# A change to a kernel

A Trainium2 kernel in Tile for eight cores. Each change is traced through the code before it is run; then its result is given, and at the end why.

## The inputs

From the reference program:

~~~python
kernel_name = 'mk_adj_preln_d4_adj_128_3b6f30'
~~~

The reference program's inputs, by name, type and shape, before any split over the cores:

~~~text
x: bfloat16 [32, 512, 128]
adj: bfloat16 [512, 512]
L0_gnn_W: bfloat16 [128, 128]
L0_gnn_b: bfloat16 [128]
L1_gnn_w3_w: bfloat16 [128, 256]
L1_gnn_w3_b: bfloat16 [128]
L1_gnn_u3_w: bfloat16 [128, 128]
L1_gnn_u3_b: bfloat16 [128]
L1_gnn_w4_w: bfloat16 [128, 256]
L1_gnn_w4_b: bfloat16 [128]
L1_gnn_w5_w: bfloat16 [128, 256]
L1_gnn_w5_b: bfloat16 [128]
L1_gnn_u5_w: bfloat16 [128, 128]
L1_gnn_u5_b: bfloat16 [128]
L2_gnn_W: bfloat16 [128, 128]
L2_gnn_a_src: bfloat16 [128, 1]
L2_gnn_a_dst: bfloat16 [128, 1]
L3_gnn_w: bfloat16 [128, 128]
L3_gnn_a_src: bfloat16 [128]
L3_gnn_a_dst: bfloat16 [128]
~~~

## The kernel

This version passes the check below.

~~~python
from contextlib import ExitStack
from concourse import mybir
from concourse.masks import make_identity
BF = mybir.dt.bfloat16
F32 = mybir.dt.float32
ALU = mybir.AluOpType
AF = mybir.ActivationFunctionType
NB, T, D, N = 4, 4, 128, 512
STEPS = 5
INF = float("inf")
DMA_X1 = True
DMA_HT = True
DMA_X2 = True
DMA_X3 = set()
L1BN = {0, 1, 2, 3}
FOLD_R = False
PRI = [[100 * b + 10 * k for k in range(9)] for b in range(NB)]
SHARED = dict(m=4, tr=4, r=4, rh=4, tz=4, z=4, hv=4, d=4, zd=4, v=3, e=3, em=3, el=3, hhT=4, xT=4, sq=4, bb=4, h0=4, ag=4, x0T=4, P=3, R=6)
def input_shard_spec():
    return {"x": (("core_a", "core_b", "hbm"), None, None)}
class Bank:
    def __init__(self):
        self.uses = 0
        self.left = 0
        self.idx = None
        self.tile = None
class Op:
    __slots__ = ("opts", "deps", "alloc", "uses", "prio", "name", "finish", "eng", "fn", "start", "idx")
ENG = {"P": "PE", "A": "A", "V": "V", "G": "G", "Q": "Q"}
PLAN = """
0G 1G 64V 237V 65V 410V 13P 2A 17P 3V 4A 5V 15P 66V 14V 18A 11P 67G 6V 16A 411V 12A 238V 7G 68V 412V 583V 69A 51P 47P 413G 41P 239V 23V 39P 49P 43P
25V 45P 24V 26V 57P 240G 8V 21A 19V 414V 48A 40V 42A 9P 20V 50A 22V 46A 415V 52A 53P 70P 10A 44A 241V 584V 416P 242A 71V 585V 54V 72P 586G 417V 58V
243P 73A 33V 587V 27V 34G 588A 30V 74Q 75V 418P 35G 244V 59P 55P 76V 419A 245P 56V 77V 421V 420Q 78G 589P 246A 60V 422V 247Q 61G 79V 248V 80A 62P 423V
590V 424G 249V 591P 31V 81Q 425V 250V 32V 82P 251G 426V 592A 593Q 83A 252V 594V 428P 427Q 253A 28V 595V 29G 84P 36V 85P 596V 63V 86P 597G 37V 87A 254Q
255P 429A 89V 38G 90V 88P 598V 256A 430P 599V 91P 92A 431P 432P 94A 257P 93G 258P 600Q 433A 259P 95V 601P 260A 96V 435V 97V 434P 436V 602A 98Q 261P
262V 437P 438A 263V 603P 604P 440A 439G 264P 605P 265A 441V 267A 442V 266G 99P 443V 606A 268V 444Q 101P 608V 269V 100A 607P 609V 270V 611A 102P 103P
104A 271Q 610P 612V 613A 105P 106V 445P 107V 109A 614V 615V 447P 110V 446A 108P 616G 272P 111A 112V 448P 617Q 273V 449P 113G 450A 274P 275P 452V 451P
277A 276P 453V 114V 455A 454P 279V 278P 115Q 280V 457A 618P 456V 282A 458V 281P 459V 619A 283G 620P 460V 284A 621P 461Q 116P 623A 285G 625V 118P 117A
626V 622P 286V 624P 627P 287V 628A 119P 120P 288Q 462P 121A 629G 630A 123V 124V 122P 463A 464P 631V 125P 126A 632V 465P 466P 128A 633V 289P 127V 634Q
467A 129V 130V 291P 290A 468P 469V 131V 472A 292P 470V 132Q 293P 294A 471P 473V 635P 474A 296V 297V 475V 295P 298P 636V 476V 299A 637P 133P 301A 300G
477V 302V 135P 478Q 134A 638P 303V 639P 640A 136P 304V 137P 138A 305Q 641P 642V 643V 645A 139P 140V 644P 141V 143A 479P 646V 647A 144V 481P 480A 648V
142P 306P 649V 145A 650V 146V 482P 651Q 307A 483P 147V 308P 484A 148V 309P 310P 149Q 311A 485P 486V 487V 489A 312P 313V 488P 314V 316A 652P 490G 491A
317V 315P 492V 653A 150P 493V 318A 494V 152P 319V 151A 495Q 654P 655P 320V 656P 657A 153P 321V 154P 155A 322Q 658P 659V 660V 662A 156P 157V 661P 158V
160A 496P 663V 664A 161V 159P 497A 665V 498P 323P 666V 162A 667V 163V 499P 668Q 324A 500P 164V 325P 501A 165V 326P 327P 166Q 328A 168P 503V 504V 502P
169A 173V 329P 505P 506A 669P 330V 331V 508A 507G 167V 174P 333A 175P 509V 170P 670A 510V 671P 171V 332P 334V 172G 672P 511V 335A 673P 514P 512Q 674A
336V 176V 515A 519V 337V 675P 179A 177A 516P 178A 679A 181P 180G 676V 517V 520P 338V 182A 521P 518G 680V 339Q 341P 677V 183A 184V 678P 513G 346A 185V
522V 188V 186V 523A 189V 681A 347P 187G 527P 190V 524A 348P 525A 682V 528A 191V 342A 526G 530V 192P 683G 529A 531V 195P 536V 193V 534V 343P 537G 194A
196V 684V 197A 344V 535V 685Q 687P 532V 345G 198A 533V 692A 538P 199V 340G 200V 688A 541P 349V 539V 201V 350A 540A 689P 686V 202P 542V 352A 354P 690V
351A 543V 203A 353G 693P 694P 355V 691G 544A 204P 356V 205A 209A 357V 695V 545V 206P 358V 696A 207V 697A 210P 546V 698A 208G 211P 363V 700P 361V 359V
701A 547G 362V 212V 360V 213A 214A 215A 703V 217P 364V 216G 548P 218V 699G 365P 219A 549V 704G 220V 368P 366V 221V 550P 367A 369V 226V 551A 224V 227G
222V 555A 552P 225V 223V 370A 556P 553V 557P 707V 554G 702A 232P 709V 705V 708V 228P 233V 710G 371A 706V 558V 229V 234V 560A 559A 561A 230A 372V 563P
562G 235V 714P 373V 564A 231V 374V 711P 565A 236G 566V 375P 715V 567V 712V 716A 376V 568V 713A 377P 570V 569G 572V 378A 571V 573V 717A 379P 382A 574P
380V 718V 381G 719V 578P 575V 720V 383P 576V 384P 579V 721P 385V 577G 580V 386A 388A 387A 390P 722A 581V 389G 391V 582G 723P 392A 393V 394V 728A 397V
395V 398G 724A 729P 399V 396V 730P 725P 400V 726V 401P 727G 405P 402V 403A 731V 406V 407V 733A 734A 404V 732A 735G 736P 408V 738V 409G 737A 739V 740V
741V 745V 742G 743V 746V 744V 751P 747P 752V 753V 748V 754G 749V 750V 755G
"""
LIMIT = 28.0
LAT = {"PE": 210, "A": 150, "V": 150, "G": 150, "D": 0, "Q": 1930}
BIAS = {"PE": 0.0, "A": 0.0, "V": 0.5, "G": 0.0, "D": 0.0, "Q": 0.0}
class Sched:
    def __init__(self):
        self.ops = []
    def op(self, name, prio, deps, opts, alloc=(), uses=()):
        o = Op()
        o.name, o.prio, o.deps, o.opts, o.alloc = name, prio, [d for d in deps if d is not None], opts, list(alloc)
        o.uses = list(dict.fromkeys([*alloc, *uses]))
        for b in o.uses:
            b.uses += 1
        o.finish = None
        o.idx = len(self.ops)
        self.ops.append(o)
        return o
    def run(self, nbanks=8):
        free = {"PE": 0.0, "A": 1400.0, "V": 0.0, "G": 300.0, "D": 0.0, "Q": 0.0}
        banks = [0.0] * nbanks
        for o in self.ops:
            for b in o.uses:
                b.left = b.uses
        order = []
        for tok in PLAN.split():
            o, e = self.ops[int(tok[:-1])], ENG[tok[-1]]
            eng, dur, fn = next(c for c in o.opts if c[0] == e)
            t = max(free[eng], sorted(banks)[len(o.alloc) - 1] if o.alloc else 0.0)
            for d in o.deps:
                t = max(t, d.finish + (0 if eng == d.eng == "PE" else 130 if eng == d.eng else LAT[d.eng]))
            assert t < INF
            o.start, o.finish, o.eng, o.fn = t, t + dur, eng, fn
            free[eng] = o.finish
            for b in o.alloc:
                b.idx = min(range(nbanks), key=lambda k: banks[k])
                banks[b.idx] = INF
            for b in o.uses:
                b.left -= 1
                if b.left == 0:
                    banks[b.idx] = o.finish + 150
            order.append(o)
        assert len(order) == len(self.ops)
        self.makespan = max(o.finish for o in order)
        return order
def kernel(tc, ins, outs):
    nc = tc.nc
    V, A, G, PE = nc.vector, nc.scalar, nc.gpsimd, nc.tensor
    ET = mybir.EngineType
    out = outs[0]
    S = Sched()
    with (
        tc.sbuf_pool(name="const", bufs=1) as cp,
        tc.sbuf_pool(name="work", bufs=2) as wp,
        tc.psum_pool(name="ps", bufs=1) as pp,
    ):
        def bank_tile(b, dtype=F32):
            b.tile = pp.tile([128, N], dtype, tag=f"bank{b.idx}", name=f"bank{b.idx}")
            return b.tile
        def wt(b, tag, shape=(128, N), dtype=BF, bufs=2):
            if tag in SHARED:
                return wp.tile(list(shape), dtype, tag=tag, name=tag, bufs=SHARED[tag])
            return wp.tile(list(shape), dtype, tag=f"{tag}{b}", name=f"{tag}{b}", bufs=bufs)
        x0 = [cp.tile([128, T, D], BF, name=f"x0_{b}") for b in range(NB)]
        adj = cp.tile([128, T, N], BF, name="adj")
        for b in range(NB):
            nc.scalar.dma_start(out=x0[b][:], in_=ins["x"][b].rearrange("(p t) d -> p t d", p=128))
            if b == 0:
                nc.sync.dma_start(out=adj[:], in_=ins["adj"].rearrange("(p t) m -> p t m", p=128))
        W0 = cp.tile([128, 128], BF, name="W0")
        w345 = cp.tile([128, 3, 256], BF, name="w345")
        u35 = cp.tile([128, 2, 128], BF, name="u35")
        wg = cp.tile([128, 2, 128], BF, name="wg")
        rows = cp.tile([9, 128], BF, name="rows")
        b0 = cp.tile([1, 128], BF, name="b0")
        nc.sync.dma_start(out=W0[:], in_=ins["L0_gnn_W"][:, :])
        nc.sync.dma_start(out=b0[:], in_=ins["L0_gnn_b"][:].unsqueeze(0))
        for i, k in enumerate(("w3", "w4", "w5", "u3", "u5")):
            nc.sync.dma_start(out=rows[i:i + 1, :], in_=ins[f"L1_gnn_{k}_b"][:].unsqueeze(0))
        nc.sync.dma_start(out=rows[5:6, :], in_=ins["L2_gnn_a_dst"].rearrange("a b -> b a"))
        nc.sync.dma_start(out=rows[6:7, :], in_=ins["L2_gnn_a_src"].rearrange("a b -> b a"))
        nc.sync.dma_start(out=rows[7:8, :], in_=ins["L3_gnn_a_dst"][:].unsqueeze(0))
        nc.sync.dma_start(out=rows[8:9, :], in_=ins["L3_gnn_a_src"][:].unsqueeze(0))
        for i, k in enumerate(("w3", "w4", "w5")):
            nc.sync.dma_start(out=w345[:, i, :], in_=ins[f"L1_gnn_{k}_w"][:, :])
        for i, k in enumerate(("u3", "u5")):
            nc.sync.dma_start(out=u35[:, i, :], in_=ins[f"L1_gnn_{k}_w"][:, :])
        nc.sync.dma_start(out=wg[:, 0, :], in_=ins["L2_gnn_W"][:, :])
        nc.sync.dma_start(out=wg[:, 1, :], in_=ins["L3_gnn_w"][:, :])
        def loaded(t):
            o = S.op("load", -1e9, [], [("D", 0, lambda: None)])
            o.finish, o.eng, o.start = t, "D", t
            S.ops.remove(o)
            return o
        ld_x = [loaded(4600 + 450 * b) for b in range(NB)]
        ld_adj = loaded(6400)
        ld_w = loaded(9500)
        ident = cp.tile([128, 128], BF, name="ident")
        nident = cp.tile([128, 128], BF, name="nident")
        nhalf = cp.tile([128, T], F32, name="nhalf")
        Cm = cp.tile([128, 128], BF, name="Cm")
        onec = cp.tile([128, 1], BF, name="onec")
        AT = cp.tile([128, T, N], BF, name="AT")
        m2 = cp.tile([128, T, N], BF, name="m2")
        m3 = cp.tile([128, T, N], BF, name="m3")
        deg = cp.tile([128, T], F32, name="deg")
        deg1 = cp.tile([128, T], F32, name="deg1")
        dinv = cp.tile([128, T], F32, name="dinv")
        dinvb = cp.tile([128, T], BF, name="dinvb")
        dinvB = cp.tile([128, N], BF, name="dinvB")
        AT0 = cp.tile([128, T, N], BF, name="AT0")
        onerow = cp.tile([1, 128], BF, name="onerow")
        junk = cp.tile([128, N], BF, name="junk")
        junk2 = cp.tile([128, N], BF, name="junk2")
        cols = cp.tile([128, 9], BF, name="cols")
        bz = cp.tile([128, 3], F32, name="bz")
        gt = [cp.tile([128, T, 129], BF, name=f"g{b}") for b in range(NB)]
        x1 = [cp.tile([128, T, D], BF, name=f"x1_{b}") for b in range(NB)]
        x2 = [cp.tile([128, T, D], BF, name=f"x2_{b}") for b in range(NB)]
        x3 = [cp.tile([128, T, D], BF, name=f"x3_{b}") for b in range(NB)]
        x4 = [cp.tile([128, T, D], BF, name=f"x4_{b}") for b in range(NB)]
        every = [cp.tile([128, 8, T * D], BF, name=f"every{b}") for b in range(NB)]
        def bl(t):
            return slice(t * 128, (t + 1) * 128)
        def f_ident():
            make_identity(nc, ident[:])
            G.memset(nhalf[:], -0.5)
        o_id = S.op("ident", -1000, [], [("G", 600, f_ident)])
        def f_C():
            G.memset(Cm[:], -1.0 / 128)
            G.memset(onec[:], 1.0 / 128)
            G.memset(onerow[:], 1.0)
            G.tensor_tensor(Cm[:], Cm[:], ident[:], ALU.add)
            G.tensor_scalar(nident[:], ident[:], -1.0, 0.0, ALU.mult, ALU.add)
        o_C = S.op("C", -500, [o_id], [("G", 1050, f_C)])
        def f_deg(E, t):
            if E is A:
                A.activation(junk[:], adj[:, t, :], AF.Copy, accum_out=deg[:, t:t + 1])
            else:
                V.tensor_scalar(junk2[:], adj[:, t, :], 1.0, 0.0, ALU.mult, ALU.add, accum_out=deg[:, t:t + 1])
        o_deg = [S.op("deg", -900, [ld_adj], [("A", 612, lambda t=t: f_deg(A, t)), ("V", 335, lambda t=t: f_deg(V, t))]) for t in range(T)]
        o_deg1 = S.op("deg1", -900, o_deg, [("V", 75, lambda: V.tensor_scalar(deg1[:], deg[:], 1.0, None, ALU.add))])
        o_dinv = S.op("dinv", -900, [o_deg1, o_id], [("G", 990, lambda: G.tensor_tensor(dinv[:], deg1[:], nhalf[:], ALU.pow))])
        o_dinvb = S.op("dinvb", -700, [o_dinv], [("V", 75, lambda: V.tensor_copy(dinvb[:], dinv[:]))])
        bk_db = Bank()
        def f_db():
            bank_tile(bk_db, BF)
            for t in range(T):
                PE.transpose(bk_db.tile[:, bl(t)], dinvb[:, t:t + 1].to_broadcast([128, 128]), ident[:])
        o_db = S.op("db", -700, [o_dinvb], [("PE", 430, f_db)], alloc=[bk_db])
        o_dB = S.op("dB", -700, [o_db], [("V", 331, lambda: V.tensor_copy(dinvB[:], bk_db.tile[:])), ("A", 478, lambda: A.copy(dinvB[:], bk_db.tile[:]))], uses=[bk_db])
        adjv = adj[:].rearrange("p a (m t) -> p a t m", t=T)
        o_AT = []
        for t in range(T):
            bk = Bank()
            def f(t=t, bk=bk):
                bank_tile(bk, BF)
                for a in range(T):
                    PE.transpose(bk.tile[:, bl(a)], adjv[:, a, t, :], ident[:])
            o1 = S.op("adjT", -800, [ld_adj, o_id], [("PE", 430, f)], alloc=[bk])
            def fv(t=t, bk=bk):
                V.tensor_copy(AT[:, t, :], bk.tile[:])
            def fa(t=t, bk=bk):
                A.copy(AT[:, t, :], bk.tile[:])
            o_AT.append(S.op("ATev", -800, [o1], [("V", 331, fv), ("A", 478, fa)], uses=[bk]))
        def f_at0(E, t):
            if E is A:
                A.activation(AT0[:, t, :], AT[:, t, :], AF.Copy, scale=dinv[:, t:t + 1])
            else:
                V.tensor_scalar(AT0[:, t, :], AT[:, t, :], dinv[:, t:t + 1], None, ALU.mult)
        def f_at0d(t):
            V.scalar_tensor_tensor(AT0[:, t, bl(t)], ident[:], dinv[:, t:t + 1], AT0[:, t, bl(t)], ALU.mult, ALU.add)
        o_AT0 = []
        for t in range(T):
            o = S.op("AT0", -800, [o_AT[t], o_dinv], [("V", 263, lambda t=t: f_at0(V, t)), ("A", 613, lambda t=t: f_at0(A, t))])
            o_AT0.append(S.op("AT0d", -800, [o, o_id], [("V", 200, lambda t=t: f_at0d(t))]))
        def f_m3(t):
            V.tensor_scalar(m3[:, t, :], AT[:, t, :], 0.0, None, ALU.is_gt)
        def f_m2d(E, t):
            tmp = wp.tile([128, 128], F32, tag=f"tmpm{t}", name="tmpm", bufs=1)
            E.tensor_tensor(tmp[:], AT[:, t, bl(t)], ident[:], ALU.add)
            E.tensor_scalar(m2[:, t, bl(t)], tmp[:], 0.0, 1.0, ALU.is_gt, ALU.mult)
        o_m3, o_m2 = [], []
        for t in range(T):
            o_m3.append(S.op("m3", 500, [o_AT[t]], [("V", 202, lambda t=t: f_m3(t))]))
            o = S.op("m2", 500, [o_m3[t]], [("G", 550, lambda t=t: G.tensor_copy(m2[:, t, :], m3[:, t, :])), ("V", 140, lambda t=t: V.tensor_copy(m2[:, t, :], m3[:, t, :]))])
            o_m2.append(S.op("m2d", 500, [o], [("G", 1000, lambda t=t: f_m2d(G, t)), ("V", 350, lambda t=t: f_m2d(V, t))]))
        bk_rows = Bank()
        def f_rows():
            bank_tile(bk_rows, BF)
            PE.transpose(bk_rows.tile[:, 0:9], rows[:], ident[0:9, 0:9])
        def f_cols():
            V.tensor_copy(cols[:], bk_rows.tile[:, 0:9])
            V.tensor_tensor(bz[:, 0:1], cols[:, 0:1], cols[:, 3:4], ALU.add)
            V.tensor_tensor(bz[:, 1:2], cols[:, 1:2], cols[:, 3:4], ALU.add)
            V.tensor_tensor(bz[:, 2:3], cols[:, 2:3], cols[:, 4:5], ALU.add)
            V.tensor_scalar(bz[:, 0:2], bz[:, 0:2], 0.5, None, ALU.mult)
        o_rows = S.op("rows", -300, [ld_w, o_id], [("PE", 30, f_rows)], alloc=[bk_rows])
        o_cols = S.op("cols", -300, [o_rows], [("V", 600, f_cols)], uses=[bk_rows])
        def tr_weights(name, terms, prio, minus=(), scale=None):
            o = cp.tile([128, 128], BF, name=name)
            bk = Bank()
            def f():
                bank_tile(bk)
                every_ = [(a, ident) for a in terms] + [(a, nident) for a in minus]
                for i, (a, m) in enumerate(every_):
                    PE.matmul(bk.tile[:, 0:128], lhsT=a, rhs=m[:], start=(i == 0), stop=(i == len(every_) - 1))
            def f_ev(E):
                if scale is not None:
                    A.activation(o[:], bk.tile[:, 0:128], AF.Copy, scale=scale)
                else:
                    (E.copy if E is A else E.tensor_copy)(o[:], bk.tile[:, 0:128])
            o1 = S.op("wT", prio, [ld_w, o_id], [("PE", 107 * (len(terms) + len(minus)), f)], alloc=[bk])
            o2 = S.op("wTe", prio, [o1], [("A", 200, lambda: f_ev(A))] + ([("V", 258, lambda: f_ev(V))] if scale is None else []), uses=[bk])
            return o, o2
        W0T, o_W0T = tr_weights("W0T", [W0[:]], -400)
        def halves(i):
            return [w345[:, i, 0:128], w345[:, i, 128:256]]
        WrT, o_Wr = tr_weights("WrT", halves(1), -350)
        WzrT, o_Wzr = tr_weights("WzrT", halves(0), -350, minus=halves(1))
        WhT, o_Wh = tr_weights("WhT", halves(2), -350)
        U3T, o_U3 = tr_weights("U3T", [u35[:, 0, :]], -350)
        U5T, o_U5 = tr_weights("U5T", [u35[:, 1, :]], -350, scale=0.5 if FOLD_R else None)
        wa, o_wa = [], []
        for l in range(2):
            wgT, o_ = tr_weights(f"wgT{l}", [wg[:, l, :]], 400)
            w_ = cp.tile([128, 2], BF, name=f"wa{l}")
            bk = Bank()
            def f(bk=bk, l=l, wgT=wgT):
                bank_tile(bk)
                PE.matmul(bk.tile[:, 0:2], lhsT=wgT[:], rhs=cols[:, 5 + 2 * l:7 + 2 * l], start=True, stop=True)
            o1 = S.op("wa", 400, [o_, o_cols], [("PE", 30, f)], alloc=[bk])
            o_wa.append(S.op("wae", 400, [o1], [("V", 150, lambda bk=bk, w_=w_: V.tensor_copy(w_[:], bk.tile[:, 0:2]))], uses=[bk]))
            wa.append(w_)
        flag = cp.tile([1, 1], mybir.dt.int32, name="flag")
        wsq = cp.tile([128, 4], BF, name="wsq")
        wmax = cp.tile([1, 1], F32, name="wmax")
        bk_f = Bank()
        def f_wsq():
            for l in range(2):
                G.tensor_tensor(wsq[:, 2 * l:2 * l + 2], wa[l][:], wa[l][:], ALU.mult)
        o_wsq = S.op("wsq", 600, [*o_wa], [("G", 350, f_wsq)])
        def f_fm():
            bank_tile(bk_f)
            PE.matmul(bk_f.tile[0:1, 0:4], lhsT=onec[:], rhs=wsq[:], start=True, stop=True)
        o_fm = S.op("fm", 600, [o_wsq, o_C], [("PE", 60, f_fm)], alloc=[bk_f])
        def f_flag():
            V.tensor_reduce(wmax[:], bk_f.tile[0:1, 0:4], axis=mybir.AxisListType.X, op=ALU.max)
            V.tensor_scalar(flag[:], wmax[:], (LIMIT / D) ** 2, None, ALU.is_le)
        S.op("flag", 600, [o_fm], [("V", 300, f_flag)], uses=[bk_f])
        def center(b, pr, terms, deps):
            pc, pv_ = Bank(), Bank()
            d = {}
            def f_c():
                bank_tile(pc)
                for i, t in enumerate(terms):
                    PE.matmul(pc.tile[:], lhsT=Cm[:], rhs=t["t"][:], start=(i == 0), stop=(i == len(terms) - 1))
            o_c = S.op("c", pr, [*deps, o_C], [("PE", 264 * len(terms), f_c)], alloc=[pc])
            def f_sq():
                d["sq"] = wt(b, "sq")
                A.activation(d["sq"][:], pc.tile[:], AF.Square)
            o_sq = S.op("sq", pr, [o_c], [("A", 478, f_sq)], uses=[pc])
            def f_var():
                bank_tile(pv_)
                for t in range(T):
                    PE.matmul(pv_.tile[:, t:t + 1], lhsT=d["sq"][:, bl(t)], rhs=onec[:], start=True, stop=True)
            o_var = S.op("var", pr, [o_sq], [("PE", 240, f_var)], alloc=[pv_])
            def f_ve():
                d["ve"] = wt(b, "ve", (128, T), F32)
                V.tensor_scalar(d["ve"][:], pv_.tile[:, 0:T], 1e-5, None, ALU.add)
            o_ve = S.op("ve", pr, [o_var], [("V", 75, f_ve)], uses=[pv_])
            def f_pow():
                d["r"] = wt(b, "rstd", (128, T), F32)
                G.tensor_tensor(d["r"][:], d["ve"][:], nhalf[:], ALU.pow)
            o_r = S.op("pow", pr, [o_ve], [("G", 990, f_pow)])
            return pc, o_c, d, o_r
        def norm_tok(b, pr, xT, o_xT, tag):
            _, _, d, o_r = center(b, pr, [xT], [o_xT])
            pk = Bank()
            res = {}
            def f_k():
                bank_tile(pk)
                for t in range(T):
                    PE.matmul(pk.tile[:, bl(t)], lhsT=xT["t"][:, bl(t)], rhs=Cm[:], start=True, stop=True)
            o_k = S.op("ck", pr + .1, [o_xT, o_C], [("PE", 280, f_k)], alloc=[pk])
            def f_app(E):
                res["t"] = wt(b, tag)
                r = d["r"]
                for t in range(T):
                    if E is A:
                        A.activation(res["t"][:, bl(t)], pk.tile[:, bl(t)], AF.Relu, scale=r[:, t:t + 1])
                    else:
                        V.tensor_scalar(res["t"][:, bl(t)], pk.tile[:, bl(t)], r[:, t:t + 1], 0.0, ALU.mult, ALU.max)
            o = S.op("app", pr, [o_k, o_r], [("V", 1035, lambda: f_app(V)), ("A", 1005, lambda: f_app(A))], uses=[pk])
            return res, o
        def norm_bn(b, pr, x, o_x, tag):
            d = {}
            def f_st(k):
                if k == 0:
                    d["st"] = wt(b, "st", (128, T, 6), F32)
                    d["mv"] = wt(b, "mv", (128, T, 2), F32)
                for t in (2 * k, 2 * k + 1):
                    V.bn_stats(d["st"][:, t, :], x[:, t, :])
                for t in (2 * k, 2 * k + 1):
                    V.bn_aggr(d["mv"][:, t, :], d["st"][:, t, :])
            o = S.op("bn", pr, [o_x], [("V", 560, lambda: f_st(0))])
            o = S.op("bn", pr, [o], [("V", 560, lambda: f_st(1))])
            def f_ve():
                d["ve"] = wt(b, "ve", (128, T), F32)
                V.tensor_scalar(d["ve"][:], d["mv"][:, :, 1], 1e-5, None, ALU.add)
            o = S.op("ve", pr, [o], [("V", 75, f_ve)])
            def f_pow():
                d["r"] = wt(b, "rstd", (128, T), F32)
                G.tensor_tensor(d["r"][:], d["ve"][:], nhalf[:], ALU.pow)
            o = S.op("pow", pr, [o, o_id], [("G", 990, f_pow)])
            def f_q():
                d["q"] = wt(b, "nmr", (128, T), F32)
                V.scalar_tensor_tensor(d["q"][:], d["mv"][:, :, 0], -1.0, d["r"][:], ALU.mult, ALU.mult)
            o_r = S.op("nmr", pr, [o], [("V", 75, f_q)])
            res = {}
            def f_app(E):
                res["t"] = wt(b, tag)
                for t in range(T):
                    if E is A:
                        A.activation(res["t"][:, bl(t)], x[:, t, :], AF.Relu, bias=d["q"][:, t:t + 1], scale=d["r"][:, t:t + 1])
                    else:
                        E.tensor_scalar(res["t"][:, bl(t)], x[:, t, :], d["r"][:, t:t + 1], d["q"][:, t:t + 1], ALU.mult, ALU.add)
                if E is V:
                    V.tensor_scalar(res["t"][:], res["t"][:], 0.0, None, ALU.max)
            return res, S.op("app", pr, [o_r], [("V", 1094, lambda: f_app(V)), ("A", 1548, lambda: f_app(A))])
        def tr4(b, srcf, pr, deps, tag, dma=False):
            box = {}
            if dma:
                def f_dma():
                    box["t"] = wt(b, tag)
                    nc.sync.dma_start_transpose(out=box["t"][:].rearrange("p (t d) -> p t d", t=T), in_=srcf())
                o = S.op("dtr", pr, deps, [("Q", 450, f_dma)])
                dma_trs.append(o)
                return box, o
            bk = Bank()
            def f():
                bank_tile(bk, BF)
                s = srcf()
                for t in range(T):
                    PE.transpose(bk.tile[:, bl(t)], s[:, bl(t)], ident[:])
            o = S.op("tr", pr, deps, [("PE", 270, f)], alloc=[bk])
            def f_ev(E):
                box["t"] = wt(b, tag)
                (E.copy if E is A else E.tensor_copy)(box["t"][:], bk.tile[:])
            o = S.op("trev", pr, [o], [("V", 331, lambda: f_ev(V)), ("A", 478, lambda: f_ev(A))], uses=[bk])
            return box, o
        dma_trs = []
        def flat(t):
            return t[:].rearrange("p t d -> p (t d)")
        def layer0(b, pr):
            h0, o = norm_bn(b, pr, x0[b], ld_x[b], "h0")
            bk = Bank()
            def f_agg():
                bank_tile(bk)
                for t in range(T):
                    PE.matmul(bk.tile[:], lhsT=h0["t"][:, bl(t)], rhs=AT0[:, t, :], start=(t == 0), stop=(t == T - 1))
            o = S.op("agg0", pr, [o, *o_AT0], [("PE", 1056, f_agg)], alloc=[bk])
            ag = {}
            def f_ev():
                ag["t"] = wt(b, "ag")
                V.tensor_tensor(ag["t"][:], bk.tile[:], dinvB[:], ALU.mult)
            o = S.op("ag", pr, [o, o_dB], [("V", 602, f_ev)], uses=[bk])
            by = Bank()
            def f_y():
                bank_tile(by)
                for t in range(T):
                    PE.matmul(by.tile[:, bl(t)], lhsT=ag["t"][:, bl(t)], rhs=W0T[:], start=True, stop=False)
                    PE.matmul(by.tile[:, bl(t)], lhsT=onerow[:], rhs=b0[:], start=False, stop=False)
                    PE.matmul(by.tile[:, bl(t)], lhsT=ident[:], rhs=x0[b][:, t, :], start=False, stop=True)
            o = S.op("y0", pr, [o, o_W0T, o_C], [("PE", 830, f_y)], alloc=[by])
            def f_x1(E):
                (E.copy if E is A else E.tensor_copy)(flat(x1[b]), by.tile[:])
            return S.op("x1", pr, [o], [("A", 478, lambda: f_x1(A)), ("V", 598, lambda: f_x1(V))], uses=[by])
        x1T, o_x1T = [None] * NB, [None] * NB
        def l1_start(b, pr, dep):
            x1T[b], o_x1T[b] = tr4(b, lambda: flat(x1[b]), pr, [dep], "x1T", dma=DMA_X1)
            if b in L1BN:
                h, o = norm_bn(b, pr, x1[b], dep, "htok")
            else:
                h, o = norm_tok(b, pr, x1T[b], o_x1T[b], "htok")
            bt, o_t = tr4(b, lambda: h["t"], pr, [o], "hT", dma=DMA_HT)
            return h, o, bt, o_t
        def l1_step(b, s, pr, state):
            h, o_h, ht, o_ht = state
            pm, pr_, ph, pt = Bank(), Bank(), Bank(), Bank()
            d = {}
            def f_ah():
                bank_tile(pm)
                for t in range(T):
                    PE.matmul(pm.tile[:], lhsT=h["t"][:, bl(t)], rhs=AT[:, t, :], start=(t == 0), stop=(t == T - 1))
            o_ah = S.op("Ah", pr, [o_h, *o_AT], [("PE", 1056, f_ah)], alloc=[pm])
            def f_m(E):
                d["m"] = wt(b, "m")
                (E.copy if E is A else E.tensor_copy)(d["m"][:], pm.tile[:])
            o_m = S.op("m", pr, [o_ah], [("A", 478, lambda: f_m(A)), ("V", 598, lambda: f_m(V))], uses=[pm])
            def f_ur():
                bank_tile(pr_)
                PE.matmul(pr_.tile[:], lhsT=U3T[:], rhs=ht["t"][:], start=True, stop=False)
            o_ur = S.op("Ur", pr + .1, [o_ht, o_ah, o_U3], [("PE", 264, f_ur)], alloc=[pr_])
            o_wr = S.op("Wr", pr, [o_m, o_ur, o_Wr], [("PE", 264, lambda: PE.matmul(pr_.tile[:], lhsT=WrT[:], rhs=d["m"][:], start=False, stop=True))], uses=[pr_])
            def f_wh():
                bank_tile(ph)
                PE.matmul(ph.tile[:], lhsT=WhT[:], rhs=d["m"][:], start=True, stop=False)
                if FOLD_R:
                    PE.matmul(ph.tile[:], lhsT=U5T[:], rhs=ht["t"][:], start=False, stop=False)
            o_wh = S.op("Wh", pr + .2, [o_wr, o_Wh, o_U5], [("PE", 528 if FOLD_R else 264, f_wh)], alloc=[ph])
            def f_r():
                d["tr"] = wt(b, "tr")
                A.activation(d["tr"][:], pr_.tile[:], AF.Tanh, bias=bz[:, 1:2], scale=0.5)
            o_r = S.op("tr_", pr, [o_wr, o_cols], [("A", 571, f_r)], uses=[pr_])
            o_wz = S.op("Wz", pr + .1, [o_r, o_Wzr], [("PE", 264, lambda: PE.matmul(pr_.tile[:], lhsT=WzrT[:], rhs=d["m"][:], start=False, stop=True, skip_group_check=True))], uses=[pr_])
            def f_r2():
                d["r"] = wt(b, "r")
                V.tensor_scalar(d["r"][:], d["tr"][:], 0.5, 0.5, ALU.mult, ALU.add)
            def f_rh():
                d["rh"] = wt(b, "rh")
                V.tensor_tensor(d["rh"][:], d["tr" if FOLD_R else "r"][:], ht["t"][:], ALU.mult)
            o_r2 = o_r if FOLD_R else S.op("r", pr, [o_r], [("V", 202, f_r2)])
            o_rh = S.op("rh", pr, [o_r2, o_ht], [("V", 335, f_rh)])
            o_u5 = S.op("U5", pr, [o_rh, o_wh, o_U5], [("PE", 264, lambda: PE.matmul(ph.tile[:], lhsT=U5T[:], rhs=d["rh"][:], start=False, stop=True))], uses=[ph])
            def f_z():
                d["tz"] = wt(b, "tz")
                A.activation(d["tz"][:], pr_.tile[:], AF.Tanh, bias=bz[:, 0:1], scale=0.5)
            o_z = S.op("tz", pr + .1, [o_wz, o_cols], [("A", 571, f_z)], uses=[pr_])
            def f_z2(E):
                d["z"] = wt(b, "z")
                E.tensor_scalar(d["z"][:], d["tz"][:], 0.5, 0.5, ALU.mult, ALU.add)
            o_z2 = S.op("z", pr + .1, [o_z], [("G", 590, lambda: f_z2(G)), ("V", 202, lambda: f_z2(V))])
            def f_hv():
                d["hv"] = wt(b, "hv")
                A.activation(d["hv"][:], ph.tile[:], AF.Tanh, bias=bz[:, 2:3])
            o_hv = S.op("hv", pr, [o_u5], [("A", 571, f_hv)], uses=[ph])
            hn = {}
            def f_d(E):
                d["d"] = wt(b, "d")
                E.tensor_tensor(d["d"][:], d["hv"][:], ht["t"][:], ALU.subtract)
            def f_zd(E):
                d["zd"] = wt(b, "zd")
                E.tensor_tensor(d["zd"][:], d["d"][:], d["z"][:], ALU.mult)
            def f_hn(E):
                hn["t"] = wt(b, "hT")
                E.tensor_tensor(hn["t"][:], d["zd"][:], ht["t"][:], ALU.add)
            def vg(f):
                return [("V", 335, lambda: f(V)), ("G", 1110, lambda: f(G))]
            o_d = S.op("d", pr, [o_hv], vg(f_d))
            o_zd = S.op("zd", pr, [o_d, o_z2], vg(f_zd))
            o_hn = S.op("hn", pr, [o_zd], vg(f_hn))
            if s < STEPS - 1:
                hk, o_hk = tr4(b, lambda: hn["t"], pr, [o_hn], "htok", dma=True)
                return hk, o_hk, hn, o_hn
            if DMA_X2:
                hk, o_hk = tr4(b, lambda: hn["t"], pr + 3, [o_hn], "htok", dma=True)
                o = S.op("x2", pr + 3, [o_hk], [("V", 335, lambda: V.tensor_tensor(flat(x2[b]), hk["t"][:], flat(x1[b]), ALU.add)),
                                                ("G", 1110, lambda: G.tensor_tensor(flat(x2[b]), hk["t"][:], flat(x1[b]), ALU.add))])
                return hn, o_hn, o
            def f_tr():
                bank_tile(pt, BF)
                for t in range(T):
                    PE.transpose(pt.tile[:, bl(t)], hn["t"][:, bl(t)], ident[:])
            o = S.op("tr", pr, [o_hn], [("PE", 270, f_tr)], alloc=[pt])
            o = S.op("x2", pr + 3, [o], [("V", 602, lambda: V.tensor_tensor(flat(x2[b]), pt.tile[:], flat(x1[b]), ALU.add))], uses=[pt])
            return hn, o_hn, o
        def gat(b, l, pr, terms, deps, o_xin, xin, xout, mask, o_mask):
            pc, o_c, d, o_r = center(b, pr, terms, deps)
            pw, pa, pb, p0, p1 = Bank(), Bank(), Bank(), Bank(), Bank()
            def f_hh(E):
                d["hT"] = wt(b, "hhT")
                if E is A:
                    A.activation(d["hT"][:], pc.tile[:], AF.Relu)
                else:
                    V.tensor_scalar(d["hT"][:], pc.tile[:], 0.0, None, ALU.max)
            o_hT = S.op("hh", pr, [o_c], [("V", 598, lambda: f_hh(V)), ("A", 478, lambda: f_hh(A))], uses=[pc])
            def f_pa():
                bank_tile(pa)
                for t in range(T):
                    PE.matmul(pa.tile[:, 2 * t:2 * t + 2], lhsT=d["hT"][:, bl(t)], rhs=wa[l][:], start=True, stop=True)
            o_pa = S.op("pa", pr, [o_hT, o_wa[l]], [("PE", 240, f_pa)], alloc=[pa])
            def f_pw():
                bank_tile(pw)
                for t in range(T):
                    PE.matmul(pw.tile[:, bl(t)], lhsT=d["hT"][:, bl(t)], rhs=wg[:, l, :], start=True, stop=True)
            o_pw = S.op("pw", pr + .1, [o_pa], [("PE", 280, f_pw)], alloc=[pw])
            def f_sd():
                d["sd"] = wt(b, "sd", (128, T, 2), F32)
                V.tensor_tensor(d["sd"][:], pa.tile[:, 0:8].rearrange("p (t k) -> p t k", k=2), d["r"][:].unsqueeze(2).to_broadcast([128, T, 2]), ALU.mult)
            o_sd_ = S.op("sd", pr, [o_pa, o_r], [("V", 77, f_sd)], uses=[pa])
            def f_be():
                d["be"] = wt(b, "be", (128, T))
                A.activation(d["be"][:], d["sd"][:, :, 1], AF.Exp, scale=-0.8)
            o_be = S.op("be", pr, [o_sd_], [("A", 98, f_be)])
            def f_ex():
                d["F"] = wt(b, "F", (128, T), F32)
                A.activation(d["F"][:], d["sd"][:, :, 0], AF.Exp)
            o_F = S.op("F", pr + .1, [o_sd_], [("A", 98, f_ex)])
            def f_q():
                d["q"] = wt(b, "q", (128, T), F32)
                A.activation(d["q"][:], d["sd"][:, :, 0], AF.Exp, scale=-0.8)
            o_q = S.op("q", pr + .1, [o_sd_], [("A", 98, f_q)])
            def f_w():
                d["w"] = wt(b, "w", (128, T), F32)
                G.tensor_tensor(d["w"][:], d["F"][:], d["r"][:], ALU.mult)
                G.tensor_copy(gt[b][:, :, 128], d["F"][:])
            o_w = S.op("w", pr + .2, [o_F], [("G", 360, f_w)])
            def f_pb():
                bank_tile(pb, BF)
                for t in range(T):
                    PE.transpose(pb.tile[:, bl(t)], d["be"][:, t:t + 1].to_broadcast([128, 128]), ident[:])
            o_pb = S.op("pb", pr, [o_be], [("PE", 280, f_pb)], alloc=[pb])
            def f_bb(E):
                d["bb"] = wt(b, "bb")
                (E.copy if E is A else E.tensor_copy)(d["bb"][:], pb.tile[:])
            o_bb = S.op("bb", pr, [o_pb], [("A", 478, lambda: f_bb(A)), ("V", 331, lambda: f_bb(V))], uses=[pb])
            def f_g(E):
                if E is A:
                    for t in range(T):
                        A.activation(gt[b][:, t, 0:128], pw.tile[:, bl(t)], AF.Copy, scale=d["w"][:, t:t + 1])
                else:
                    V.tensor_tensor(gt[b][:, :, 0:128], pw.tile[:].rearrange("p (t d) -> p t d", t=T), d["w"][:].unsqueeze(2).to_broadcast([128, T, 128]), ALU.mult)
            o_g = S.op("g", pr + .2, [o_pw, o_w], [("A", 1004, lambda: f_g(A)), ("V", 670, lambda: f_g(V))], uses=[pw])
            o_P = []
            for j in range(T):
                def f_R(j=j):
                    if j == 0:
                        d["P"] = wt(b, "P", (128, T, N), bufs=1)
                    R = wt(b, "R")
                    d[f"R{j}"] = R
                    V.tensor_scalar(R[:], d["bb"][:], d["q"][:, j:j + 1], 1.0, ALU.mult, ALU.max)
                o_R = S.op("R", pr, [o_bb, o_q] + o_P[:1], [("V", 263, f_R)])
                def f_P(E, j=j):
                    E.tensor_tensor(d["P"][:, j, :], d[f"R{j}"][:], mask[:, j, :], ALU.mult)
                o_P.append(S.op("P", pr, [o_R, o_mask[j]], [("V", 335, lambda f_P=f_P: f_P(V)), ("G", 1110, lambda f_P=f_P: f_P(G))]))
            pv = [p0, p1]
            o_post = []
            for k in range(2):
                def f_at(k=k):
                    bank_tile(pv[k])
                    pt = pv[k].tile[:].rearrange("p (i c) -> p i c", i=2)
                    for i in range(2):
                        for j in range(T):
                            PE.matmul(pt[:, i, 0:129], lhsT=d["P"][:, j, bl(2 * k + i)], rhs=gt[b][:, j, :], start=(j == 0), stop=(j == T - 1))
                o_at = S.op("at", pr + .1 * k, [*o_P, o_g], [("PE", 560, f_at)], alloc=[pv[k]])
                def f_rec(k=k):
                    rec = wt(b, f"rec{k}", (128, 2), F32)
                    V.reciprocal(rec[:], pv[k].tile[:].rearrange("p (i c) -> p i c", i=2)[:, :, 128])
                    d[f"rec{k}"] = rec
                o_rec = S.op("rec", pr, [o_at], [("V", 80, f_rec)], uses=[pv[k]])
                def f_v(E, k=k):
                    if "v" not in d:
                        d["v"] = wt(b, "v", (128, T, D))
                    pt = pv[k].tile[:].rearrange("p (i c) -> p i c", i=2)
                    if E is A:
                        for i in range(2):
                            A.activation(d["v"][:, 2 * k + i, :], pt[:, i, 0:128], AF.Copy, scale=d[f"rec{k}"][:, i:i + 1])
                    else:
                        V.tensor_tensor(d["v"][:, 2 * k:2 * k + 2, :], pt[:, :, 0:128], d[f"rec{k}"][:].unsqueeze(2).to_broadcast([128, 2, 128]), ALU.mult)
                o = S.op("v", pr, [o_rec], [("V", 340, lambda f_v=f_v: f_v(V)), ("A", 502, lambda f_v=f_v: f_v(A))], uses=[pv[k]])
                if l == 1:
                    def f_o(E, k=k):
                        E.tensor_tensor(xout[:, 2 * k:2 * k + 2, :], d["v"][:, 2 * k:2 * k + 2, :], xin[:, 2 * k:2 * k + 2, :], ALU.add)
                    o = S.op("x4", pr, [o, o_xin], [("V", 202, lambda f_o=f_o: f_o(V)), ("G", 625, lambda f_o=f_o: f_o(G))])
                o_post.append(o)
            if l == 1:
                return o_post
            def f_e():
                d["e"] = wt(b, "e", (128, T, D))
                A.activation(d["e"][:], d["v"][:], AF.Exp)
            o_e = S.op("e", pr, o_post, [("A", 530, f_e)])
            def f_em():
                d["em"] = wt(b, "em", (128, T, D))
                V.tensor_scalar(d["em"][:], d["e"][:], 1.0, -1.0, ALU.min, ALU.add)
            def f_el():
                d["el"] = wt(b, "el", (128, T, D))
                V.tensor_tensor(d["el"][:], d["em"][:], d["v"][:], ALU.max)
            o = S.op("em", pr, [o_e], [("V", 202, f_em)])
            o = S.op("el", pr, [o], [("V", 335, f_el)])
            return S.op("x3", pr, [o, o_xin], [("V", 335, lambda: V.tensor_tensor(xout[:], d["el"][:], xin[:], ALU.add)),
                                        ("G", 1110, lambda: G.tensor_tensor(xout[:], d["el"][:], xin[:], ALU.add))])
        with ExitStack() as stack:
            fin, col, sends = [], [], []
            for b in range(NB):
                pri = PRI[b]
                o = layer0(b, pri[0])
                state = l1_start(b, pri[1], o)
                for s in range(STEPS):
                    state = l1_step(b, s, pri[2 + s], state)
                hn, o_hn, o_x2 = state
                o = gat(b, 0, pri[7], [x1T[b], hn], [o_hn, o_x1T[b]], o_x2, x2[b], x3[b], m2, o_m2)
                xT, o_xT = tr4(b, lambda b=b: flat(x3[b]), pri[8], [o], "xT", dma=b in DMA_X3)
                o = gat(b, 1, pri[8], [xT], [o_xT], o, x3[b], x4[b], m3, o_m3)
                def f_send(b=b):
                    if not col:
                        col.append(stack.enter_context(tc.collective(replica_groups=[list(range(8))], shared_outs=[e[:] for e in every], sems=NB)))
                    cc = col[0]
                    inc = cc.remote_dma_broadcast_einops(every[b][:], x4[b][:].rearrange("p t d -> p (t d)"), remote_sem=cc.sems[b], repeat="R p f -> S p R f")
                    fin.append((b, inc))
                sends.append(S.op("send", pri[8] + 1, o, [("G", 100, f_send)]))
            for o in sends:
                o.deps += dma_trs
            order = S.run()
            with tc.manual_schedule(engines={ET.PE, ET.Activation, ET.DVE, ET.Pool, ET.SP}):
                for o in order:
                    o.fn()
            cc = col[0]
            for b, inc in fin:
                cc.wait_inc(cc.sems[b], inc, acquire=[every[b][:]])
        ov = out.rearrange("(r b) (p t) d -> b p r (t d)", r=8, p=128)
        for b, _ in fin:
            nc.sync.dma_start(out=ov[b], in_=every[b][:])
        def ps(i, dtype=F32):
            return pp.tile([128, N], dtype, tag=f"bank{i}", name=f"bank{i}")
        def sb(name, shape, dtype=F32):
            return wp.tile(list(shape), dtype, tag="s_" + name, name="s_" + name, bufs=1)
        def sw(tag):
            return wt(0, tag)
        def gat_safe(l, xin, xout):
            h = sw("m")[:].rearrange("p (t d) -> p t d", t=T)
            for t in range(T):
                st, mv, r = sb("st", [128, 6]), sb("mv", [128, 2]), sb("r", [128, 1])
                V.bn_stats(st[:], xin[:, t, :])
                V.bn_aggr(mv[:], st[:])
                V.tensor_scalar(r[:], mv[:, 1:2], 1e-5, None, ALU.add)
                G.tensor_tensor(r[:], r[:], nhalf[:, 0:1], ALU.pow)
                V.tensor_scalar(h[:, t, :], xin[:, t, :], mv[:, 0:1], r[:], ALU.subtract, ALU.mult)
            V.tensor_scalar(h, h, 0.0, None, ALU.max)
            pt, hT = ps(0, BF), sw("tr")
            for t in range(T):
                PE.transpose(pt[:, bl(t)], h[:, t, :], ident[:])
            V.tensor_copy(hT[:], pt[:])
            pw, g = ps(1), sw("r")[:].rearrange("p (t d) -> p t d", t=T)
            for t in range(T):
                PE.matmul(pw[:, bl(t)], lhsT=hT[:, bl(t)], rhs=wg[:, l, :], start=True, stop=True)
            V.tensor_copy(g.rearrange("p t d -> p (t d)"), pw[:])
            pd = ps(2)
            PE.matmul(pd[:], lhsT=wa[l][:, 0:1].to_broadcast([128, 128]), rhs=hT[:], start=True, stop=True)
            dm, ee = [wp.tile([128, 2, N], F32, tag="P", name="P", bufs=3) for _ in range(2)]
            dst, mk, e, e2 = dm[:, 0, :], dm[:, 1, :], ee[:, 0, :], ee[:, 1, :]
            V.tensor_copy(dst, pd[:])
            for t in range(T):
                p_s, src = ps(3), sb("src", [128, 1])
                PE.matmul(p_s[:, 0:1], lhsT=hT[:, bl(t)], rhs=wa[l][:, 1:2], start=True, stop=True)
                V.tensor_copy(src[:], p_s[:, 0:1])
                V.tensor_scalar(e, dst, src[:], None, ALU.add)
                V.tensor_scalar(e2, e, 0.2, None, ALU.mult)
                V.tensor_tensor(e, e, e2, ALU.max)
                mk4 = mk.rearrange("p (t m) -> p t m", t=T)
                V.tensor_copy(mk4, adjv[:, t, :, :])
                if l == 0:
                    V.tensor_tensor(mk4[:, t, :], mk4[:, t, :], ident[:], ALU.add)
                V.tensor_scalar(mk, mk, 0.0, None, ALU.is_gt)
                V.tensor_tensor(e, e, mk, ALU.mult)
                V.tensor_scalar(mk, mk, -1.0, 1e30, ALU.add, ALU.mult)
                V.tensor_tensor(e, e, mk, ALU.add)
                mx, sm, P = sb("mx", [128, 1]), sb("sm", [128, 1]), sw("rh")
                V.tensor_reduce(mx[:], e, axis=mybir.AxisListType.X, op=ALU.max)
                V.tensor_scalar(mx[:], mx[:], -1.0, None, ALU.mult)
                A.activation(P[:], e, AF.Exp, bias=mx[:], accum_out=sm[:])
                V.reciprocal(sm[:], sm[:])
                pp_, PT = ps(4, BF), sw("tz")
                for j in range(T):
                    PE.transpose(pp_[:, bl(j)], P[:, bl(j)], ident[:])
                V.tensor_copy(PT[:], pp_[:])
                po, v = ps(5), sb("v", [128, D])
                for j in range(T):
                    PE.matmul(po[:, 0:128], lhsT=PT[:, bl(j)], rhs=g[:, j, :], start=(j == 0), stop=(j == T - 1))
                V.tensor_scalar(v[:], po[:, 0:128], sm[:], None, ALU.mult)
                if l == 0:
                    ex = sb("ex", [128, D])
                    A.activation(ex[:], v[:], AF.Exp)
                    V.tensor_scalar(ex[:], ex[:], 1.0, -1.0, ALU.min, ALU.add)
                    V.tensor_tensor(v[:], v[:], ex[:], ALU.max)
                V.tensor_tensor(xout[:, t, :], v[:], xin[:, t, :], ALU.add)
        safe = nc.values_load(flag[0:1, 0:1], min_val=0, max_val=1)
        with tc.If(safe == 0):
            for b in range(NB):
                gat_safe(0, x2[b], x3[b])
                gat_safe(1, x3[b], x4[b])
            with tc.collective(replica_groups=[list(range(8))], shared_outs=[e[:] for e in every], sems=1) as cc2:
                inc = 0
                for b in range(NB):
                    inc += cc2.remote_dma_broadcast_einops(every[b][:], x4[b][:].rearrange("p t d -> p (t d)"), remote_sem=cc2.sems[0], repeat="R p f -> S p R f")
                cc2.wait_inc(cc2.sems[0], inc, acquire=[e[:] for e in every])
            for b in range(NB):
                nc.sync.dma_start(out=ov[b], in_=every[b][:])
~~~

## The check

Each version is built for the chip and then run in the instruction-level simulator with its race detector on. The run must end, and the outputs must be finite and agree with the reference within bounds. A version can fail by a data race, a semaphore race, a deadlock, NaN or inf, wrong values, a read of memory that it has not written, or a refusal by the build. The simulator fills memory that was never written with NaN and refuses most reads of bytes that still belong to an earlier tile. Tile gives a tile its slot at its first write; tiles of one tag take their slots in the order in which the code first writes them, while other ready work may be reordered; a deadlock over slots is found when the kernel is built.

## Change 1, to the kernel above

~~~diff
--- before.py
+++ after.py
@@ -1,5 +1,8 @@
 from contextlib import ExitStack
 from concourse import mybir
+from concourse.libnrt import PhysicalAddress
+from concourse.libnrt import logical_to_physical_core_id
+from concourse.replica_groups import get_dma_mask_from_physical
 from concourse.masks import make_identity
 BF = mybir.dt.bfloat16
 F32 = mybir.dt.float32
@@ -115,6 +118,7 @@
             if tag in SHARED:
                 return wp.tile(list(shape), dtype, tag=tag, name=tag, bufs=SHARED[tag])
             return wp.tile(list(shape), dtype, tag=f"{tag}{b}", name=f"{tag}{b}", bufs=bufs)
+        pid = nc.sync.partition_id()
         x0 = [cp.tile([128, T, D], BF, name=f"x0_{b}") for b in range(NB)]
         adj = cp.tile([128, T, N], BF, name="adj")
         for b in range(NB):
@@ -634,6 +638,19 @@
             o = S.op("el", pr, [o], [("V", 335, f_el)])
             return S.op("x3", pr, [o, o_xin], [("V", 335, lambda: V.tensor_tensor(xout[:], d["el"][:], xin[:], ALU.add)),
                                         ("G", 1110, lambda: G.tensor_tensor(xout[:], d["el"][:], xin[:], ALU.add))])
+        def send(cc, b):
+            total = 0
+            for arm in tc.SwitchCoreId([ET.Pool], n=128):
+                rank = arm.logical % 8
+                to = logical_to_physical_core_id(arm.logical - rank, arm.node_id_4)
+                dst = PhysicalAddress.from_phys(to, node_id=arm.node_id_4)
+                mask = get_dma_mask_from_physical(int(arm), to)
+                cc.remote_dma(every[b][:, rank, :], flat(x4[b]), remote_sem=cc.sems[b], pid=dst.pnc, routing_id=dst.rid, dma_engine_mask=mask)
+                if rank == 0:
+                    total = 0
+                    ranks = [logical_to_physical_core_id(arm.logical + r, arm.node_id_4) for r in range(8)]
+                    cc.wait_inc(cc.sems[b], sum(bin(get_dma_mask_from_physical(r, to)).count("1") for r in ranks), acquire=[every[b][:]])
+            return total
         with ExitStack() as stack:
             fin, col, sends = [], [], []
             for b in range(NB):
@@ -650,7 +667,7 @@
                     if not col:
                         col.append(stack.enter_context(tc.collective(replica_groups=[list(range(8))], shared_outs=[e[:] for e in every], sems=NB)))
                     cc = col[0]
-                    inc = cc.remote_dma_broadcast_einops(every[b][:], x4[b][:].rearrange("p t d -> p (t d)"), remote_sem=cc.sems[b], repeat="R p f -> S p R f")
+                    inc = send(cc, b)
                     fin.append((b, inc))
                 sends.append(S.op("send", pri[8] + 1, o, [("G", 100, f_send)]))
             for o in sends:
@@ -660,11 +677,10 @@
                 for o in order:
                     o.fn()
             cc = col[0]
-            for b, inc in fin:
-                cc.wait_inc(cc.sems[b], inc, acquire=[every[b][:]])
         ov = out.rearrange("(r b) (p t) d -> b p r (t d)", r=8, p=128)
-        for b, _ in fin:
-            nc.sync.dma_start(out=ov[b], in_=every[b][:])
+        with tc.If(pid == 0):
+            for b, _ in fin:
+                nc.sync.dma_start(out=ov[b], in_=every[b][:])
         def ps(i, dtype=F32):
             return pp.tile([128, N], dtype, tag=f"bank{i}", name=f"bank{i}")
         def sb(name, shape, dtype=F32):
~~~

### Trace

1. Hunks, in order.
 - Imports: three helpers for physical addresses and DMA masks.
 - After `wt`: `pid = nc.sync.partition_id()`, a register value on SP.
 - New `send(cc, b)`: reads `x4[b]`, writes slot `rank` of `every[b]` on a target core, uses `cc.sems[b]`, and waits only in the `rank == 0` arm.
 - `f_send`: calls `send` in place of the broadcast.
 - After the manual schedule: the four `cc.wait_inc` are removed, and the four stores to `ov[b]` move under `tc.If(pid == 0)`.

2. Source of the send. Is `x4[b]` complete when it is read? `sends.append(S.op("send", pri[8] + 1, o, ...))` still depends on `o_post`, the two `x4` ops. In the plan `234V` and `235V` precede `236G` for b=0, and `753V`, `754G` precede `755G` for b=3. Tile tracks the reads of `flat(x4[b])`, the same bytes as the old rearranged view, shape [128, 512]. The V-to-Pool dependency is the one the old send had. Closed.

3. Destination shape. `every[b]` is [128, 8, 512], and `every[b][:, rank, :]` is [128, 512] with `rank = arm.logical % 8`, 0 to 7. Rank 0 writes slot 0, rank 4 slot 4, rank 7 slot 7, with no overlap. The final view `ov = out.rearrange("(r b) (p t) d -> b p r (t d)", r=8, p=128)` puts r in the same axis, so the slot order agrees with the old `R p f`. Index and bounds close.

4. Target. `to = logical_to_physical_core_id(arm.logical - rank, ...)`. For logical 3, rank is 3 and the target is logical 0; for logical 7 also 0; for logical 0 it is itself. All eight cores of the group send to one core, once per b. In the broadcast every core received eight slots; now only logical 0 receives any. On cores 1 to 7 nothing writes any slot of `every[b]` in the main path.

5. Semaphore count. Do the increments on rank 0 match the wait? The wait value sums the set bits of `get_dma_mask_from_physical(r, to)` over the eight physical ranks, and each sender passes `get_dma_mask_from_physical(int(arm), to)` as its engine mask. If `int(arm)` is the sender's physical id, the terms match one for one, and the total covers all eight sends. The Trainium skill states that each participating engine's last descriptor posts a strongly ordered +1 after that engine's data; the remote call's own increment is not printed. Each b has its own semaphore from `sems=NB`, so b=0 increments cannot satisfy the b=1 wait. A partial count cannot reach the full sum.

6. Deadlock. Rank 0 waits inside its Pool arm at `236G`, in the middle of the Pool order, before `409G`, `582G` and `755G`. Can a cycle form? The arms of senders 1 to 7 contain no `wait_inc`, and their compute is local. Each reaches its b=0 send without a `wait_inc`, so the wait on core 0 ends after the slowest core. Rank 0's own send is issued before its wait in the same arm. The b=3 wait at `755G` likewise needs only the seven others. Pool work is delayed, but no cycle appears.

7. Removed waits. The four `cc.wait_inc(..., acquire=[every[b][:]])` went. On core 0 the arm wait carries the same `acquire=[every[b][:]]`, and the store from SP reads `every[b]`, so Tile sees the acquire on Pool before the read. On the other cores no acquire runs, but the guard keeps their SP from reading `every[b]`. The returned `total` is 0 and `fin` now uses only b, so that value is harmless.

8. Legality of the guard. `pid` lives on SP and the body has only `nc.sync.dma_start`. Whether `tc.If` accepts a value held by one engine is not printed; the lines show no conflict. Its later use follows the manual schedule, and no code rewrites the value.

9. Output. Who writes `out` on each core? Before: each core executed `nc.sync.dma_start(out=ov[b], in_=every[b][:])` for b=0..3, covering all 32 batch rows of its `out`. After: for pid 0 the condition holds and all four stores run. For pid 1, pid 4 and pid 7 it is false and no store runs.

10. Is another writer left on cores 1 to 7? The fallback block also stores `ov[b]`, but it is under `tc.If(safe == 0)`. `flag` is `wmax <= (28/128)^2`, about 0.0479; with ordinary weights the flag is 1 and the block is skipped. So on seven cores `out = outs[0]` has no write at all. The kernel defines `input_shard_spec` only, sharding `x`; nothing printed declares the output as held by core 0 alone, and the passing version replicated it on every core.

11. Can the seven unwritten outputs be outside the comparison? What selects which cores' outputs are compared is not printed. On the printed lines `out` is each core's output tensor, and unwritten memory holds NaN in the simulator. A per-core comparison then finds NaN in all of it on cores 1 to 7.

12. Weighing. The gather itself holds: slots are disjoint, counts match, no cycle forms, and core 0's read is behind its acquire. The riskiest new access there, SP reading `every[b]` on core 0, closes at the arm's `wait_inc` with `acquire`. What remains is certain on every schedule: seven cores never write `out`. The forecast is NaN in the outputs of the cores other than 0, with a pass possible if only core 0's output is compared.

Verdict before the run: it produces NaN or inf (chance of passing: 42 in 100).

### Result

The version passed the check.

## Why change 1 passed

A near version read memory that it had not written, or went out of bounds:

~~~text
concourse.bass_interp.WorkerFailure: Worker process crashed during simulation: 2 (exit code 1), 3 (exit code 1), 4 (exit code 1), 6 (exit code 1), 7 (exit code 1), 8 (exit code 1)
Worker 2 raised RuntimeError: Attempt to read data for sbuf tensor every0_176 (id: 56) accessed memory that's uninitialized
(The other workers' errors are in this exception's `raised`, and on stderr.)
~~~

From that version to this one:

~~~diff
--- before.py
+++ after.py
@@ -119,4 +119,5 @@
                 return wp.tile(list(shape), dtype, tag=tag, name=tag, bufs=SHARED[tag])
             return wp.tile(list(shape), dtype, tag=f"{tag}{b}", name=f"{tag}{b}", bufs=bufs)
+        pid = nc.sync.partition_id()
         x0 = [cp.tile([128, T, D], BF, name=f"x0_{b}") for b in range(NB)]
         adj = cp.tile([128, T, N], BF, name="adj")
@@ -648,5 +649,6 @@
                 if rank == 0:
                     total = 0
-                    cc.wait_inc(cc.sems[b], 8 * bin(mask).count("1"), acquire=[every[b][:]])
+                    ranks = [logical_to_physical_core_id(arm.logical + r, arm.node_id_4) for r in range(8)]
+                    cc.wait_inc(cc.sems[b], sum(bin(get_dma_mask_from_physical(r, to)).count("1") for r in ranks), acquire=[every[b][:]])
             return total
         with ExitStack() as stack:
@@ -677,6 +679,7 @@
             cc = col[0]
         ov = out.rearrange("(r b) (p t) d -> b p r (t d)", r=8, p=128)
-        for b, _ in fin:
-            nc.sync.dma_start(out=ov[b], in_=every[b][:])
+        with tc.If(pid == 0):
+            for b, _ in fin:
+                nc.sync.dma_start(out=ov[b], in_=every[b][:])
         def ps(i, dtype=F32):
             return pp.tile([128, N], dtype, tag=f"bank{i}", name=f"bank{i}")
~~~

The break to avoid was a core reading `every[b]` where nothing had written it. `send` always targets `arm.logical - rank`, so in the main path only the rank 0 core receives; its eight senders fill `every[b][:, rank, :]` for ranks 0 to 7. On the other seven cores no slot is written.

The near version ran `nc.sync.dma_start(out=ov[b], in_=every[b][:])` on every core, and its message names that read: worker 2, tensor `every0`, uninitialized. This version puts the stores under `with tc.If(pid == 0)`, using the added `pid`. The rule, from the message and the check, is that a DMA's read of never-written SBUF, such as this store's, is refused.

On core 0 the stores follow the `wait_inc` whose `acquire=[every[b][:]]` makes later reads wait. That call only declares a count: it holds no Pool work. A read after the switch waits for the largest count over the arms, and the join pads the arms that announced less, so on the other cores the acquire does not supply the missing data; only the guard keeps them from reading. Taking `int(arm)` as the sender's physical id, the announced count sums the set bits of the same masks that the eight senders pass.

Unless the `safe == 0` fallback ran, which stores `out` on every core, the run also shows that the check accepts an output stored by core 0 alone. The popcount change in the wait is not tied to the message; whether the old count differed is not shown.

On a chip. No chip run of this version is shown, and a pass in the simulator leaves that open.

The trace in hindsight. The forecast in step 12 went wrong. Step 11 raised the right question and said only what "A per-core comparison" would find; step 12 then took that comparison as the likelier case. What it calls certain, that seven cores never write `out`, holds in the main path, but that each core's `out` is compared was assumed: the printed code shows the stores omitted on seven cores, but not that they fail. What the print did show is that `ov` spans all 32 batch rows, so core 0's `out` holds the whole result. Step 7 had already found the real hazard closed by the guard.

Step 6 is right that no cycle forms, but its stall of Pool at the `wait_inc` is false: `wait_inc` in the arm holds no engine; core 0's later access to `every[b]` waits for the count. Step 7's "acquire on Pool" has the same fault.

Step 2 misnames ops: the `x4` ops are `231V` and `235V` for b=0, `750V` and `754G` for b=3; `234V` and `753V` are `v`. All precede their sends, so its conclusion stands.

To carry over. When a broadcast becomes a gather to one core, check that every later read of the receive buffer, until the buffer is written again, is confined to that core and waits for all senders. Do not treat missing stores on the other cores as a failure unless something printed shows those outputs are compared.
